# A change to a kernel

A Trainium2 kernel in raw Bass. Each change is traced through the code before it is run; then its result is given, and at the end why.

## The inputs

From the reference program:

~~~python
kernel_name = 'mk_flamingo_gated_d1_seqx_r8_d154a9'
~~~

The reference program's inputs, by name, type and shape:

~~~text
x: float32 [8, 128, 512]
ctx_4096: float32 [8, 128, 512]
mask_1x1xSxS2_bk0: bool [1, 1, 128, 128]
g_xattn: float32 [1]
g_ffn: float32 [1]
L0_xattn_Wq: float32 [512, 4096]
L0_xattn_Wk: float32 [512, 1024]
L0_xattn_Wv: float32 [512, 1024]
L0_xattn_Wo: float32 [4096, 512]
L0_ffn_gate_qweight: int32 [64, 1376]
L0_ffn_gate_scales: float16 [4, 1376]
L0_ffn_gate_zeros: int32 [4, 172]
L0_ffn_up_qweight: int32 [64, 1376]
L0_ffn_up_scales: float16 [4, 1376]
L0_ffn_up_zeros: int32 [4, 172]
L0_ffn_down_qweight: int32 [172, 512]
L0_ffn_down_scales: float16 [11, 512]
L0_ffn_down_zeros: int32 [11, 64]
~~~

## The kernel

This version passes the check below. Parts that the changes do not touch are left out, as marked.

~~~python
from contextlib import ExitStack
import numpy as np
import concourse.bass as bass
from concourse import mybir
ALU = mybir.AluOpType
ACT = mybir.ActivationFunctionType
F32 = mybir.dt.float32
F32R = mybir.dt.float32r
F16 = mybir.dt.float16
U32 = mybir.dt.uint32
U8 = mybir.dt.uint8
AX_X = mybir.AxisListType.X
P = 128
B = 8
T = 128
C = 512
KT = C // P
KV = 8
# ... lines 19 to 21 left out
SLOTS = KV * B
INTER = 1376
NT = 11
LAST = INTER - (NT - 1) * P
PACK = 8
WORDS = C // PACK
HALF = B // 2
ATTN_MULT = 0.08838834764831845
MAX_ATTN = 30.0
# ... lines 31 to 37 left out
TAIL = SLOTS - B
AHEAD = HALF
SHIFT = TAIL + 2
def wait(eng, s, n):
    if not isinstance(n, int) or n > 0:
        eng.wait_ge(s, n)
def split_matmul(nc, out, w_hi, w_lo, m_hi, m_lo, first, last):
    nc.tensor.matmul(out, w_hi, m_hi, start=first, stop=False)
    nc.tensor.matmul(out, w_hi, m_lo, start=False, stop=False)
    return nc.tensor.matmul(out, w_lo, m_hi, start=False, stop=last)
def flamingo_block(nc, x, ctx_in, mask, g_xattn, g_ffn, Wq, Wk, Wv, Wo,
                   gate_q, gate_s, gate_z, up_q, up_s, up_z, down_q, down_s, down_z,
                   cos_sin_t, nibble, out):
    with ExitStack() as here:
# ... lines 52 to 54 left out
        def sb(name, shape, dt):
            offset = at[0]
            at[0] += (int(np.prod(shape[1:])) * BYTES[dt] + 31) // 32 * 32
            return over(name, shape, dt, offset)
        def ps(name, shape):
            return here.enter_context(nc.psum_tensor(name, shape, F32))
        def sem(name):
            return here.enter_context(nc.semaphore(name))
        acc = sb("acc", [P, B, C], F32)
        xT_hi = sb("xT_hi", [P, KT, B, T], F32R)
        xT_lo = sb("xT_lo", [P, KT, B, T], F32R)
        def split_buffers(name, shape):
            hi = sb(f"{name}_hi", shape, F32R)
            raw = over(f"{name}_raw", shape, F32, at[0])
            lo = sb(f"{name}_lo", shape, F32R)
# ... lines 70 to 88 left out
        kT_hi = sb("kT_hi", [P, 2, HALF, T], F32R)
        kT_lo = sb("kT_lo", [P, 2, HALF, T], F32R)
# ... lines 91 to 95 left out
        qT_hi, qT_lo = zip(*[(sb(f"qT_hi{half}", [P, HALF, HG, T], F32R), sb(f"qT_lo{half}", [P, HALF, HG, T], F32R))
                             for half in range(2)])
        q_sin = sb("q_sin", [P, HALF * T], F32)
        k_sin = sb("k_sin", [P, HALF * T], F32)
        share = sb("share", [P, C], F32)
        stats = sb("stats", [P, B, 6], F32)
# ... lines 102 to 107 stand in the diff
        table_load = sb("table_load", [P, 1], F32)
        nib = sb("nib", [P, 1 + PACK], U32)
        k_tab = sb("k_tab", [P, 2, T], F32)
# ... lines 111 to 135 left out
        up_hi = over("up_hi", [P, 2, KT, P], F32R, wo_at[0] + 2 * C * 4)
        up_lo = over("up_lo", [P, 2, KT, P], F32R, wo_at[0] + 4 * C * 4)
# ... lines 138 to 140 left out
        later_sum = over("later_sum", [P, 2, C], F32, q_at)
        gate_sum = over("gate_sum", [P, 2, C], F32, q_at + 2 * C * 4)
        xn2t = over("xn2t", [P, 2, C], F32, q_at + 4 * C * 4)
        silu = over("silu", [P, 2, C], F32, q_at + 8 * C * 4)
        inner = over("inner", [P, 2, C], F32, q_at + 10 * C * 4)
        h_hi = over("h_hi", [P, 2, C], F32R, q_at + 12 * C * 4)
        h_lo = over("h_lo", [P, 2, C], F32R, q_at + 14 * C * 4)
        y16 = over("y16", [P, 2, C], F16, wq_at)
        kept_hi = over("kept_hi", [P, NT * C], F32R, wo_at[1])
        kept_lo = over("kept_lo", [P, NT * C], F32R, wo_at[1] + NT * C * 4)
# ... lines 151 to 162 left out
        ps_u = [bank_kv[:], ps_s[:]]
# ... lines 164 to 195 left out
        tot_done, inverted, norm_done = sem("tot_done"), sem("inverted"), sem("norm_done")
        p_turned, p_summed, r_spread, fold_done = sem("p_turned"), sem("p_summed"), sem("r_spread"), sem("fold_done")
        a_rounded, a_split, o_done, acc_done = sem("a_rounded"), sem("a_split"), sem("o_done"), sem("acc_done")
# ... lines 199 to 204 stand in the diff
        scaled, w_rounded, w_split = sem("scaled"), sem("w_rounded"), sem("w_split")
        ld_gate_s, gate_s_done = sem("ld_gate_s"), sem("gate_s_done")
        group_done, even_scaled, odd_scaled, gate_summed = (sem("group_done"), sem("even_scaled"), sem("odd_scaled"),
                                                            sem("gate_summed"))
        gate_centred = sem("gate_centred")
        up_done, silu_done, inner_done = sem("up_done"), sem("silu_done"), sem("inner_done")
        inner_rounded, inner_split = sem("inner_rounded"), sem("inner_split")
# ... lines 212 to 220 stand in the diff
            for n in range(8, NT + 1):
                step(0, n)
        def parts_of(s):
# ... lines 224 to 234 left out
        def q_of(s):
            return [s + AHEAD] if 0 <= s and s + AHEAD < SLOTS else []
        def k_of(s):
            return [(s + 2) // HALF] if s >= 0 and (s + 2) % HALF == 0 and (s + 2) // HALF < 2 * KV else []
        def v_of(s):
            return [B * p + b for p in range(KV // 2) for b in range(B) if 2 * B * p + V_AT[b] == s] if s >= 0 else []
# ... lines 241 to 247 stand in the diff
        wq_v = Wq.rearrange("(k p) n -> p k n", p=P)
        wk_v = Wk.rearrange("(k p) n -> p k n", p=P)
        wv_v = Wv.rearrange("(k p) n -> p k n", p=P)
        wo_v = Wo.rearrange("(h p) n -> p h n", p=P)
        with nc.Block() as block:
            @block.sync
            def _(sp):
                def load_wq(g, h):
                    if g > 0:
                        sp.wait_ge(q_done, (g - 1) * B + HALF + h + 1)
# ... lines 258 to 327 left out
                def load_q(pair, n):
                    m = pair * 2 + n
                    par = n % 2
                    cols, rows = (LAST, LAST) if isinstance(pair, int) and n == NT - 1 else (P, P)
# ... lines 332 to 338 left out
                def load_zs(pair, n):
                    m = pair * 2 + n
                    par = n % 2
                    cols = LAST if isinstance(pair, int) and n == NT - 1 else P
# ... lines 343 to 374 left out
            def _(pool):
# ... lines 376 to 447 left out
                def invert_std2(b):
                    pool.wait_ge(var2, b + 1)
                    nc.gpsimd.tensor_tensor(rstd[:, b, :], rstd[:, b, :], minus_half[:], ALU.pow).then_inc(rstd2, 1)
                def scale(pair, n):
                    m, par = pair * 2 + n, n % 2
                    wait(pool, centred, m + 1)
                    nc.gpsimd.tensor_tensor(w_full[:, par], w_full[:, par], scales[:, par, :, :], ALU.mult).then_inc(scaled, 1)
                def rest(pair, n):
                    m, par = pair * 2 + n, n % 2
                    wait(pool, w_rounded, m + 1)
                    nc.gpsimd.tensor_tensor(up_lo[:, par].rearrange("p k c -> p (k c)"), w_full[:, par, 0, :],
                                            up_hi[:, par].rearrange("p k c -> p (k c)").bitcast(F32), ALU.subtract)
# ... lines 460 to 470 stand in the diff
                    nc.gpsimd.tensor_tensor(p_lo[:], probs[:, s % 2, :], p_hi[:].bitcast(F32),
                                            ALU.subtract).then_inc(p_split, 1)
                def a_rest(s):
                    pool.wait_ge(a_rounded, s + 1)
                    nc.gpsimd.tensor_tensor(aT_lo[:], attn[:], aT_hi[:].bitcast(F32), ALU.subtract).then_inc(a_split, 1)
                def add_share(s):
                    b = s % B
                    pool.wait_ge(share_scaled, s - TAIL + 1)
                    nc.gpsimd.tensor_tensor(acc[:, b, :], acc[:, b, :], share[:], ALU.add).then_inc(acc_done, 1)
                def slot(s):
                    if runs(s - 1) and s - 1 >= SHIFT:
                        p_rest(s - 1)
                    if runs(s - 2):
                        a_rest(s - 2)
                    if TAIL <= s - 3 < SLOTS - 1:
                        add_share(s - 3)
# ... lines 487 to 494 left out
                    if s >= TAIL + 3:
                        invert_std2(s - TAIL - 3)
                    if s == TAIL + 4:
# ... lines 498 to 511 stand in the diff
                    if run:
                        add_groups(pair, n, 1)
                    if not isinstance(pair, int) or n + 2 < NT:
                        scale(pair, n + 2)
                steps(pool, step)
            @block.scalar
            def _(act):
                def round_w(kind, g, part):
                    if kind == "wq":
                        act.wait_ge(ld_wq[part], (g + 1) * 16)
                        if g > 0:
                            act.wait_ge(q_done, (g - 1) * B + HALF + part + 1)
                        nc.scalar.copy(wq_hi[part][:], wq_raw[part][:]).then_inc(wq_rounded, 1)
                    elif kind == "wk":
                        act.wait_ge(ld_wk, (g + 1) * 16)
                        wait(act, k_done, 2 * g)
                        nc.scalar.copy(wk_hi[:], wk_raw[:]).then_inc(wk_rounded, 1)
# ... lines 529 to 602 left out
                nc.scalar.activation(tgates[:], gates[:], ACT.Tanh).then_inc(tg_done, 1)
                round_q(2)
                turn_q(3)
                prep_x(6)
                prep_x(7)
# ... lines 608 to 631 stand in the diff
                    nc.scalar.copy(p_hi[:], probs[:, s % 2, :]).then_inc(p_rounded, 1)
                def round_a(s):
                    act.wait_ge(norm_done, s + 1)
                    wait(act, o_done, s)
                    nc.scalar.copy(aT_hi[:], attn[:]).then_inc(a_rounded, 1)
                def cap_and_exp(s):
                    act.wait_ge(s_done, s + 1)
                    nc.scalar.activation(ps_s[:], ps_s[:], ACT.Tanh, scale=ATTN_MULT / MAX_ATTN).then_inc(tanh_done, 1)
# ... lines 640 to 642 left out
                    nc.scalar.activation(probs[:, s % 2, :], ps_s[:], ACT.Exp,
                                         scale=MAX_ATTN).then_inc(exp_done, 1)
                def scale_share(s):
                    act.wait_ge(o_done, s + 1)
                    act.wait_ge(acc_done, s)
                    nc.scalar.activation(share[:], ps_o[:], ACT.Copy, scale=tgates[:, 0:1]).then_inc(share_scaled, 1)
                def slot(s):
# ... lines 650 to 659 left out
                    if s < 2:
                        prep_ctx(HALF + 2 * s)
                        prep_ctx(HALF + 2 * s + 1)
# ... lines 663 to 669 left out
                        turn_k(kj)
                    if runs(s):
# ... lines 672 to 731 stand in the diff
                    act.wait_ge(down_done, b + 1)
                    wait(act, sum_done, b - 1)
                    nc.scalar.copy(y16[:, b % 2, :], ps_d[b % 4][:]).then_inc(y_done, 1)
            @block.vector
            def _(dve):
                def norm_moments(b):
                    dve.wait_ge(ld_x[b], 16)
                    nc.vector.bn_stats(stats[:, b, :], acc[:, b, :]).then_inc(stats_done, 1)
                    dve.wait_ge(stats_done, b + 1)
                    nc.vector.bn_aggr(moments[:, b, :], stats[:, b, :]).then_inc(moments_done, 1)
                def norm_var(part):
                    bs = NORM_PARTS[part]
                    dve.wait_ge(moments_done, bs.stop)
                    nc.vector.tensor_scalar(rstd[:, bs, :], moments[:, bs, 1:2], EPS, None, ALU.add).then_inc(var_done, 1)
                def norm_apply(b):
                    dve.wait_ge(rstd_done, b // 2 + 1 if b < HALF else 3)
# ... lines 748 to 858 left out
                def unpack(pair, n, parts=range(2)):
                    m, par = pair * 2 + n, n % 2
                    q = packed[par][:].rearrange("p i c -> p (i c)")
                    if 0 in parts:
                        wait(dve, ld_q[par], (pair + n // 2 + 1) * (Q_LOADS * 16))
                        nc.vector.tensor_scalar(q, q, nib[:, 0:1], 15, ALU.logical_shift_right,
                                                ALU.bitwise_and).then_inc(unpacked, 1)
                    if 1 in parts:
# ... lines 867 to 873 stand in the diff
                        nc.vector.scalar_tensor_tensor(out=w_full[:, par].rearrange("p i c -> p (i c)"), in0=q[:, C:3 * C],
                                                       scalar=1.0, in1=zeros[:, par, C:3 * C], op0=ALU.subtract,
                                                       op1=ALU.subtract).then_inc(centred, 1)
                def unpack_zeros():
# ... lines 878 to 883 left out
                    dve.wait_ge(zero_step, 1)
                    nc.vector.tensor_scalar(flat, flat, 15, None, ALU.bitwise_and).then_inc(zero_step, 1)
# ... lines 886 to 896 stand in the diff
                                                   op1=ALU.add).then_inc(odd_scaled, 1)
                def moments2_of(b):
                    dve.wait_ge(acc_done, TAIL + b + 1)
                    nc.vector.bn_stats(stats[:, b, :], acc[:, b, :]).then_inc(stats2, 1)
# ... lines 901 to 906 stand in the diff
                    wait(dve, prep2_T, b - 1)
                    nc.vector.tensor_scalar(xn2t[:, b % 2, :], acc[:, b, :], moments[:, b, 0:1], rstd[:, b, :],
                                            ALU.subtract, ALU.mult).then_inc(xn2, 1)
                def norm2_lo(b):
                    dve.wait_ge(prep2_hi, b + 1)
                    nc.vector.tensor_tensor(xT_lo[:, :, b, :], by_k(norm2_banks[b]), xT_hi[:, :, b, :].bitcast(F32),
                                            ALU.subtract).then_inc(prep2_lo, 1)
                def sum_p(s):
                    dve.wait_ge(masked, s + 1)
                    wait(dve, norm_done, s)
                    nc.vector.transpose(r_tot[:], probs[:, s % 2, :]).then_inc(p_turned, 1)
                    dve.wait_ge(p_turned, s + 1)
                    wait(dve, tot_done, s)
                    nc.vector.reduce_sum(partial[:], r_tot[:].rearrange("p (c e) -> p c e", e=32), AX_X).then_inc(p_summed, 1)
                def p_rest(s):
                    dve.wait_ge(p_rounded, s + 1)
                    nc.vector.tensor_tensor(p_lo[:], probs[:, s % 2, :], p_hi[:].bitcast(F32),
                                            ALU.subtract).then_inc(p_split, 1)
                def normalise(s):
                    dve.wait_ge(tot_done, s + 1)
                    wait(dve, norm_done, s)
                    nc.vector.reciprocal(r_small[:], ps_tot[:, 0:GC // 32]).then_inc(inverted, 1)
                    dve.wait_ge(inverted, s + 1)
                    nc.vector.transpose(r_tot[:].rearrange("p (c e) -> p c e", e=32),
                                        r_small[:].unsqueeze(2).to_broadcast([P, GC // 32, 32])).then_inc(r_spread, 1)
                    dve.wait_ge(r_spread, s + 1)
                    dve.wait_ge(pv_done, s + 1)
                    wait(dve, a_split, s)
                    nc.vector.tensor_tensor(attn[:], ps_pv[:], r_tot[:], ALU.mult).then_inc(norm_done, 1)
                def add_o(s):
                    dve.wait_ge(o_done, s + 1)
                    wait(dve, acc_done, s)
# ... lines 939 to 944 stand in the diff
                    for n in q_of(s - 1):
# ... lines 946 to 957 stand in the diff
                        ctx_rest(HALF + 2 * s)
                        ctx_rest(HALF + 2 * s + 1)
                    if runs(s - 3) and s - 3 < TAIL:
                        add_o(s - 3)
# ... lines 962 to 964 left out
                        v_rest(v)
                    for kj in k_of(s - 1):
# ... lines 967 to 986 stand in the diff
                        dve.wait_ge(o_done, TAIL)
                        dve.wait_ge(v_done, KV // 2 * B)
                        unpack(0, 0, (1,))
                    if s == TAIL + 5:
                        unpack(0, 1, (0,))
                    if s == TAIL + 6:
# ... lines 993 to 1051 stand in the diff
                    nc.vector.scalar_tensor_tensor(out=acc[:, b, :], in0=y16[:, b % 2, :], scalar=tgates[:, 1:2],
                                                   in1=acc[:, b, :], op0=ALU.mult, op1=ALU.add).then_inc(sum_done, 1)
            @block.tensor
            def _(pe):
                pe.wait_ge(id_done, 1)
                def prep(b):
                    pe.wait_ge(xn_done, b + 1)
                    wait(pe, x_lo, b - 2)
                    for i in range(KT):
                        mm = nc.tensor.transpose(x_banks[b % 3][:, i * T:(i + 1) * T], xn[:, b % 2, i * P:(i + 1) * P], ident[:])
                    mm.then_inc(x_T, 1)
                def make_q(n):
                    g, half, h = q_job(n)
                    pe.wait_ge(wq_split, g * HG + h + 1)
                    if h == 0 and g == 0:
                        pe.wait_ge(x_lo, (half + 1) * HALF)
                    wait(pe, q_split, n - 1)
                    for k in range(KT):
                        mm = split_matmul(nc, q_banks[n % 2], wq_hi[h][:, k, :], wq_lo[h][:, k, :],
                                          four(xT_hi, k, half), four(xT_lo, k, half), k == 0, k == KT - 1)
                    mm.then_inc(q_done, 1)
                def make_k(kj):
# ... lines 1074 to 1079 left out
                    for k in range(KT):
                        mm = split_matmul(nc, bank_kv[:], wk_hi[:, k, :], wk_lo[:, k, :],
                                          four(cT_hi, k, half), four(cT_lo, k, half), k == 0, k == KT - 1)
                    mm.then_inc(k_done, 1)
                def make_v(v):
# ... lines 1085 to 1089 left out
                    for k in range(KT):
                        mm = split_matmul(nc, v_bank, cT_hi[:, k, b, :], cT_lo[:, k, b, :],
# ... lines 1092 to 1101 left out
                def weigh(s):
                    g, b = s // B, s % B
                    if s == 0:
                        pe.wait_ge(fold_done, 2)
                    pe.wait_ge(v_split, g // 2 * B + b + 1)
                    pe.wait_ge(p_split, s + 1)
                    wait(pe, norm_done, s)
                    pe.wait_ge(p_summed, s + 1)
                    nc.tensor.matmul(ps_tot[:, 0:GC // 32], fold[:], partial[:], start=True, stop=True).then_inc(tot_done, 1)
                    split_matmul(nc, ps_pv[:], v_hi[:, b, g % 2, :], v_lo[:, b, g % 2, :], p_hi[:], p_lo[:],
                                 True, True).then_inc(pv_done, 1)
                def project(s):
                    wp = s // B % 2
# ... lines 1115 to 1137 stand in the diff
                def step(pair, n):
                    wait(pe, gate_centred, pair * 2 + n + 1)
                    wait(pe, w_split, pair * 2 + n + 1)
                    for half in range(2):
                        gate_up(pair, n, half)
                def norm2_T(b):
                    pe.wait_ge(xn2, b + 1)
                    if b < B - 2:
                        wait(pe, prep2_lo, b - 1 if b < HALF + 1 else b)
                    for i in range(KT):
                        mm = nc.tensor.transpose(norm2_banks[b][:, i * T:(i + 1) * T], xn2t[:, b % 2, i * P:(i + 1) * P], ident[:])
                    mm.then_inc(prep2_T, 1)
                def down_first(pair, n, start):
# ... lines 1151 to 1157 stand in the diff
                                          wd_hi[0:rows, bass.ds(m * C, C)], wd_lo[0:rows, bass.ds(m * C, C)], start, last)
                        if last:
                            mm.then_inc(down_done, 1)
                    return mm
# ... lines 1162 to 1180 left out
                def slot(s):
# ... lines 1182 to 1187 left out
                    if runs(s):
                        if s == 0:
                            pe.wait_ge(tab_done, 2)
# ... lines 1191 to 1215 stand in the diff
                        step(i, n + 2)
                        down_first(i, n + 1, False).then_inc(first_down, 1)
                step(0, NT - 1)
                down_first(0, NT - 2, False).then_inc(first_down, 1)
                down_first(0, NT - 1, False)
                for b in range(HALF, B):
                    pe.wait_ge(inner_split, 2 * NT)
                    pe.wait_ge(y_done, b - HALF + 1)
                    for n in range(NT):
                        rows = LAST if n == NT - 1 else P
                        at = n * C + (b - HALF) * T
                        mm = split_matmul(nc, ps_d[b % 4][:], kept_hi[0:rows, at:at + T], kept_lo[0:rows, at:at + T],
                                          wd_hi[0:rows, n * C:(n + 1) * C], wd_lo[0:rows, n * C:(n + 1) * C],
                                          n == 0, n == NT - 1)
                    mm.then_inc(down_done, 1)
# ... lines 1231 to 1238 left out
def nibble_table():
    rows = np.arange(P)[:, None] % PACK * 4
# ... lines 1241 to 1274 left out
~~~

## The check

Each version is built for the chip and then run in the instruction-level simulator with its race detector on. The run must end, and the outputs must be finite and agree with the reference within bounds. A version can fail by a data race, a semaphore race, a deadlock, NaN or inf, wrong values, a read of memory that it has not written, or a refusal by the build. The simulator fills memory that was never written with NaN and refuses most reads of bytes that still belong to an earlier tile.

## Change 1, to the kernel above

~~~diff
--- before.py
+++ after.py
@@ -102,6 +102,7 @@
         moments = sb("moments", [P, B, 2], F32)
         rstd = sb("rstd", [P, B, 1], F32)
         minus_half = sb("minus_half", [P, 1], F32)
+        minus_mean = sb("minus_mean", [P, B, 1], F32)
         ident = sb("ident", [P, P], F32)
         gates = sb("gates", [P, 2], F32)
         tgates = sb("tgates", [P, 2], F32)
@@ -199,6 +200,7 @@
         share_scaled = sem("share_scaled")
         ld_nib, ld_q, ld_zs = sem("ld_nib"), [sem("ld_q0"), sem("ld_q1")], [sem("ld_zs0"), sem("ld_zs1")]
         stats2, moments2, var2, rstd2, xn2 = sem("stats2"), sem("moments2"), sem("var2"), sem("rstd2"), sem("xn2")
+        mean2, x2_centred = sem("mean2"), sem("x2_centred")
         prep2_T, prep2_hi, prep2_lo = sem("prep2_T"), sem("prep2_hi"), sem("prep2_lo")
         unpacked, centred = sem("unpacked"), sem("centred")
         words_clear, ld_words, zero_step, zero_stored = sem("words_clear"), sem("ld_words"), sem("zero_step"), sem("zero_stored")
@@ -212,9 +214,13 @@
         first_down, down_done, y_done, sum_done, stored = (sem("first_down"), sem("down_done"), sem("y_done"),
                                                            sem("sum_done"), sem("stored"))
         Q_LOADS, ZS_LOADS = 2 * KT + 1, 5
+        def turn(pair, n, half):
+            return 2 * half + n if isinstance(pair, int) and pair == 0 and n < 2 else 4 * pair + 2 * n + half
+        def side(pair, n, half):
+            return n if isinstance(pair, int) and pair == 0 and n < 2 else half
+        def units(pair, n):
+            return 3 + n if isinstance(pair, int) and pair == 0 and 0 <= n < 2 else 4 * pair + 2 * n + 2
         def steps(eng, step):
-            step(0, 0)
-            step(0, 1)
             with eng.Fori(1, 4) as i:
                 for n in range(2):
                     step(i, n)
@@ -241,7 +247,7 @@
         def q_job(n):
             return n // B, n % B // HALF, n % HALF
         def all_slots(slot):
-            for s in range(SLOTS + 2):
+            for s in range(SLOTS):
                 slot(s)
         def runs(s):
             return 0 <= s < SLOTS
@@ -460,11 +466,10 @@
                     nc.gpsimd.tensor_tensor(wd_lo[:, bass.ds(m * C, C)], w_full[:, par, 1, :],
                                             wd_hi[:, bass.ds(m * C, C)].bitcast(F32), ALU.subtract).then_inc(w_split, 1)
                 def add_groups(pair, n, half):
-                    m = pair * 2 + n
                     rows = LAST if isinstance(pair, int) and n == NT - 1 else P
-                    wait(pool, odd_scaled, 4 * m + 2 * half + 2)
-                    wait(pool, silu_done, 2 * m + half - 1)
-                    nc.gpsimd.tensor_tensor(gate_sum[0:rows, half, :], later_sum[0:rows, 0, :], later_sum[0:rows, 1, :],
+                    wait(pool, odd_scaled, 2 * turn(pair, n, half) + 2)
+                    wait(pool, silu_done, turn(pair, n, half) - 1)
+                    nc.gpsimd.tensor_tensor(gate_sum[0:rows, side(pair, n, half), :], later_sum[0:rows, 0, :], later_sum[0:rows, 1, :],
                                             ALU.add).then_inc(gate_summed, 1)
                 def p_rest(s):
                     pool.wait_ge(p_rounded, s + 1)
@@ -498,14 +503,28 @@
                         scale(0, 0)
                     if s == TAIL + 6:
                         rest(0, 0)
-                    if s == TAIL + 9:
-                        add_groups(0, 0, 0)
-                        invert_std2(7)
+                    if s == TAIL + 7:
                         scale(0, 1)
                 all_slots(slot)
+                a_rest(SLOTS - 2)
+                p_rest(SLOTS - 1)
+                add_share(SLOTS - 3)
+                invert_std2(5)
+                rest(0, 1)
+                add_share(SLOTS - 2)
+                a_rest(SLOTS - 1)
+                invert_std2(6)
+                add_groups(0, 0, 0)
+                invert_std2(7)
+                add_groups(0, 1, 0)
+                add_groups(0, 0, 1)
+                scale(0, 2)
+                rest(0, 2)
+                add_groups(0, 1, 1)
+                scale(0, 3)
                 def step(pair, n):
                     run = not isinstance(pair, int) or n < NT
-                    if run and not (isinstance(pair, int) and n == 0):
+                    if run:
                         add_groups(pair, n, 0)
                     if not isinstance(pair, int) or n + 1 < NT:
                         rest(pair, n + 1)
@@ -608,24 +627,34 @@
                 round_q(3)
                 def round_ffn(pair, n):
                     m, par = pair * 2 + n, n % 2
-                    wait(act, odd_scaled, 4 * (m - 1))
+                    wait(act, odd_scaled, 2 * units(pair, n - 2))
                     nc.scalar.copy(gate_s32[:, par, :], gate_s16[:, bass.ds(m, 1), :].rearrange("p m k -> p (m k)")
                                    ).then_inc(gate_s_done, 1)
                     wait(act, scaled, m + 1)
-                    wait(act, up_done, 2 * (m - 1))
+                    wait(act, up_done, units(pair, n - 2))
                     nc.scalar.copy(up_hi[:, par].rearrange("p k c -> p (k c)"), w_full[:, par, 0, :])
                     nc.scalar.copy(wd_hi[:, bass.ds(m * C, C)], w_full[:, par, 1, :]).then_inc(w_rounded, 1)
                 def scale_even(pair, n, half, k):
                     m = pair * 2 + n
                     rows = LAST if isinstance(pair, int) and n == NT - 1 else P
                     wait(act, gate_s_done, m + 1)
-                    wait(act, group_done, 8 * m + 4 * half + k + 1)
-                    wait(act, odd_scaled, 4 * m + 2 * half + k // 2 - 1)
+                    wait(act, group_done, 4 * turn(pair, n, half) + k + 1)
+                    wait(act, odd_scaled, 2 * turn(pair, n, half) + k // 2 - 1)
                     nc.scalar.activation(first_sum[0:rows, k // 2, :], ps_g[0][0:rows, :], ACT.Copy,
                                          scale=gate_s32[0:rows, n % 2, k:k + 1]).then_inc(even_scaled, 1)
                 def norm2_hi(b):
                     act.wait_ge(prep2_T, b + 1)
                     nc.scalar.copy(xT_hi[:, :, b, :], by_k(norm2_banks[b])).then_inc(prep2_hi, 1)
+                def centre2(b):
+                    act.wait_ge(mean2, b + 1)
+                    wait(act, prep2_T, b - 1)
+                    nc.scalar.activation(xn2t[:, b % 2, :], acc[:, b, :], ACT.Identity,
+                                         bias=minus_mean[:, b, :]).then_inc(x2_centred, 1)
+                def scale2(b):
+                    act.wait_ge(rstd2, b + 1)
+                    act.wait_ge(x2_centred, b + 1)
+                    nc.scalar.activation(xn2t[:, b % 2, :], xn2t[:, b % 2, :], ACT.Copy,
+                                         scale=rstd[:, b, :]).then_inc(xn2, 1)
                 def round_p(s):
                     act.wait_ge(masked, s + 1)
                     wait(act, pv_done, s)
@@ -672,60 +701,78 @@
                         cap_and_exp(s)
                     for n in q_of(s):
                         round_q(n)
-                    if s == TAIL + 8:
-                        scale_even(0, 0, 0, 0)
-                    if s == TAIL + 9:
-                        scale_even(0, 0, 0, 2)
                     if s >= TAIL + 4:
                         norm2_hi(s - TAIL - 4)
+                    if s >= TAIL + 3:
+                        centre2(s - TAIL - 3)
+                        scale2(s - TAIL - 3)
                     if s == TAIL + 5:
                         act.wait_ge(ld_gate_s, 16)
                         act.wait_ge(o_done, TAIL)
                         act.wait_ge(k_done, 2 * KV)
                         round_ffn(0, 0)
-                    if s == TAIL + 9:
-                        nc.scalar.activation(table_load[:], gates[:, 0:1], ACT.Silu)
-                        norm2_hi(6)
                 all_slots(slot)
-                norm2_hi(7)
                 def round_inner(pair, n, half):
                     m = pair * 2 + n
                     rows = LAST if isinstance(pair, int) and n == NT - 1 else P
-                    wait(act, inner_done, 2 * m + half + 1)
+                    wait(act, inner_done, turn(pair, n, half) + 1)
                     if half == 0:
                         wait(act, first_down, m - 1)
                         dst = h_hi[0:rows, n % 2, :]
                     else:
                         dst = kept_hi[0:rows, bass.ds(m * C, C)]
-                    nc.scalar.copy(dst, inner[0:rows, half, :]).then_inc(inner_rounded, 1)
+                    nc.scalar.copy(dst, inner[0:rows, side(pair, n, half), :]).then_inc(inner_rounded, 1)
                 def make_silu(pair, n, half):
-                    m = pair * 2 + n
+                    sd = side(pair, n, half)
                     rows = LAST if isinstance(pair, int) and n == NT - 1 else P
-                    wait(act, gate_summed, 2 * m + half + 1)
-                    wait(act, inner_done, 2 * m + half - 1)
-                    nc.scalar.activation(silu[0:rows, half, :], gate_sum[0:rows, half, :], ACT.Silu).then_inc(silu_done, 1)
+                    wait(act, gate_summed, turn(pair, n, half) + 1)
+                    wait(act, inner_done, turn(pair, n, half) - 1)
+                    nc.scalar.activation(silu[0:rows, sd, :], gate_sum[0:rows, sd, :], ACT.Silu).then_inc(silu_done, 1)
+                round_a(SLOTS - 2)
+                round_p(SLOTS - 1)
+                scale_share(SLOTS - 3)
+                norm2_hi(4)
+                nc.scalar.activation(table_load[:], gates[:, 0:1], ACT.Silu)
+                round_ffn(0, 1)
+                centre2(5)
+                scale2(5)
+                scale_share(SLOTS - 2)
+                round_a(SLOTS - 1)
+                scale_even(0, 0, 0, 0)
+                norm2_hi(5)
+                scale_even(0, 0, 0, 2)
+                centre2(6)
+                scale2(6)
+                make_silu(0, 0, 0)
+                norm2_hi(6)
+                scale_even(0, 1, 0, 0)
+                round_inner(0, 0, 0)
+                scale_even(0, 1, 0, 2)
+                norm2_hi(7)
+                make_silu(0, 1, 0)
+                scale_even(0, 0, 1, 0)
+                round_inner(0, 1, 0)
+                scale_even(0, 0, 1, 2)
+                make_silu(0, 0, 1)
+                round_ffn(0, 2)
+                scale_even(0, 1, 1, 0)
+                round_inner(0, 0, 1)
+                scale_even(0, 1, 1, 2)
+                make_silu(0, 1, 1)
                 def step(pair, n):
-                    first = isinstance(pair, int) and n == 0
                     run = not isinstance(pair, int) or n < NT
-                    second = isinstance(pair, int) and n == 1
-                    if run and not first and not second:
+                    if run:
                         scale_even(pair, n, 0, 0)
-                    if not first:
-                        round_inner(pair, n - 1, 1)
-                    if run and not first:
+                    round_inner(pair, n - 1, 1)
+                    if run:
                         scale_even(pair, n, 0, 2)
-                    if first or second:
-                        scale_even(pair, n, 1, 0)
                     if not isinstance(pair, int) or n + 1 < NT:
                         round_ffn(pair, n + 1)
-                    if run and not first and not second:
+                    if run:
                         scale_even(pair, n, 1, 0)
-                    if run:
                         make_silu(pair, n, 0)
                         scale_even(pair, n, 1, 2)
                         round_inner(pair, n, 0)
-                        if first:
-                            scale_even(pair, 1, 0, 0)
                         make_silu(pair, n, 1)
                 steps(act, step)
                 for b in range(B):
@@ -867,7 +914,7 @@
                         wait(dve, unpacked, m + 1)
                         wait(dve, ld_zs[par], (pair + n // 2 + 1) * (ZS_LOADS * 16))
                         wait(dve, w_split, m - 1)
-                        wait(dve, up_done, 2 * (m - 1))
+                        wait(dve, up_done, units(pair, n - 2))
                         nc.vector.scalar_tensor_tensor(out=gate_int[:, par].rearrange("p k c -> p (k c)"), in0=q[:, 0:C],
                                                        scalar=1.0, in1=zeros[:, par, 0:C], op0=ALU.subtract,
                                                        op1=ALU.subtract).then_inc(gate_centred, 1)
@@ -886,11 +933,10 @@
                     dve.wait_ge(zero_step, 2)
                     nc.vector.tensor_copy(zero_bytes[:].rearrange("p i b -> p (i b)"), flat).then_inc(zero_step, 1)
                 def scale_odd(pair, n, half, k):
-                    m = pair * 2 + n
                     rows = LAST if isinstance(pair, int) and n == NT - 1 else P
-                    wait(dve, group_done, 8 * m + 4 * half + k + 1)
-                    wait(dve, even_scaled, 4 * m + 2 * half + k // 2 + 1)
-                    wait(dve, gate_summed, 2 * m + half)
+                    wait(dve, group_done, 4 * turn(pair, n, half) + k + 1)
+                    wait(dve, even_scaled, 2 * turn(pair, n, half) + k // 2 + 1)
+                    wait(dve, gate_summed, turn(pair, n, half))
                     nc.vector.scalar_tensor_tensor(out=later_sum[0:rows, k // 2, :], in0=ps_g[1][0:rows, :],
                                                    scalar=gate_s32[0:rows, n % 2, k:k + 1],
                                                    in1=first_sum[0:rows, k // 2, :], op0=ALU.mult,
@@ -901,6 +947,8 @@
                     dve.wait_ge(stats2, b + 1)
                     nc.vector.bn_aggr(moments[:, b, :], stats[:, b, :]).then_inc(moments2, 1)
                     dve.wait_ge(moments2, b + 1)
+                    if b < B - 1:
+                        nc.vector.tensor_scalar(minus_mean[:, b, :], moments[:, b, 0:1], -1.0, None, ALU.mult).then_inc(mean2, 1)
                     nc.vector.tensor_scalar(rstd[:, b, :], moments[:, b, 1:2], EPS, None, ALU.add).then_inc(var2, 1)
                 def norm2_apply(b):
                     dve.wait_ge(rstd2, b + 1)
@@ -939,6 +987,24 @@
                     nc.vector.scalar_tensor_tensor(out=acc[:, s % B, :], in0=ps_o[:], scalar=tgates[:, 0:1],
                                                    in1=acc[:, s % B, :], op0=ALU.mult,
                                                    op1=ALU.add).then_inc(acc_done, 1)
+                def make_inner(pair, n, half):
+                    t, sd = turn(pair, n, half), side(pair, n, half)
+                    rows = LAST if isinstance(pair, int) and n == NT - 1 else P
+                    wait(dve, silu_done, t + 1)
+                    wait(dve, up_done, t + 1)
+                    wait(dve, inner_split, t - 1)
+                    nc.vector.tensor_tensor(inner[0:rows, sd, :], ps_u[sd][0:rows, :], silu[0:rows, sd, :],
+                                            ALU.mult).then_inc(inner_done, 1)
+                def inner_rest(pair, n, half):
+                    m = pair * 2 + n
+                    rows = LAST if isinstance(pair, int) and n == NT - 1 else P
+                    wait(dve, inner_rounded, turn(pair, n, half) + 1)
+                    if half == 0:
+                        lo, hi = h_lo[0:rows, n % 2, :], h_hi[0:rows, n % 2, :]
+                    else:
+                        lo, hi = kept_lo[0:rows, bass.ds(m * C, C)], kept_hi[0:rows, bass.ds(m * C, C)]
+                    nc.vector.tensor_tensor(lo, inner[0:rows, side(pair, n, half), :], hi.bitcast(F32),
+                                            ALU.subtract).then_inc(inner_split, 1)
                 def slot(s):
                     if runs(s - 1):
                         sum_p(s - 1)
@@ -946,12 +1012,8 @@
                         q_rest(n)
                     for kj in k_of(s - 1):
                         add_k(kj)
-                    if s >= TAIL + 4:
-                        norm2_apply(s - TAIL - 4)
-                    if TAIL + 5 <= s < TAIL + 9:
+                    if s >= TAIL + 5:
                         norm2_lo(s - TAIL - 5)
-                    if s == TAIL + 9:
-                        scale_odd(0, 0, 0, 3)
                     if runs(s - 1) and s - 1 < SHIFT:
                         p_rest(s - 1)
                     if s < 2:
@@ -967,20 +1029,12 @@
                         k_rest(kj)
                     for kj in k_of(s):
                         cos_k(kj)
-                    if s == TAIL + 9:
-                        norm2_lo(5)
-                    if s >= TAIL + 3 and s != TAIL + 8:
+                    if s >= TAIL + 3:
                         moments2_of(s - TAIL - 3)
-                    if s == TAIL + 9:
-                        norm2_apply(6)
                     if runs(s - 1):
                         normalise(s - 1)
                     for n in q_of(s):
                         add_q(n)
-                    if s == TAIL + 8:
-                        scale_odd(0, 0, 0, 1)
-                        moments2_of(5)
-                        norm2_lo(4)
                     if s == TAIL + 3:
                         unpack(0, 0, (0,))
                     if s == TAIL + 4:
@@ -993,59 +1047,55 @@
                         unpack(0, 1, (1,))
                     if s == 2:
                         unpack_zeros()
-                    if s == TAIL + 9:
-                        add_o(SLOTS - 1)
-                        moments2_of(7)
-                        norm2_lo(6)
                 all_slots(slot)
+                sum_p(SLOTS - 1)
+                norm2_lo(3)
+                moments2_of(5)
+                normalise(SLOTS - 1)
+                norm2_lo(4)
+                scale_odd(0, 0, 0, 1)
+                moments2_of(6)
+                scale_odd(0, 0, 0, 3)
+                norm2_lo(5)
+                make_inner(0, 0, 0)
+                add_o(SLOTS - 1)
+                moments2_of(7)
+                norm2_lo(6)
                 norm2_apply(7)
+                scale_odd(0, 1, 0, 1)
+                inner_rest(0, 0, 0)
+                scale_odd(0, 1, 0, 3)
                 norm2_lo(7)
-                def make_inner(pair, n, half):
-                    m = pair * 2 + n
-                    rows = LAST if isinstance(pair, int) and n == NT - 1 else P
-                    wait(dve, silu_done, 2 * m + half + 1)
-                    wait(dve, up_done, 2 * m + half + 1)
-                    wait(dve, inner_split, 2 * m + half - 1)
-                    nc.vector.tensor_tensor(inner[0:rows, half, :], ps_u[half][0:rows, :], silu[0:rows, half, :],
-                                            ALU.mult).then_inc(inner_done, 1)
-                def inner_rest(pair, n, half):
-                    m = pair * 2 + n
-                    rows = LAST if isinstance(pair, int) and n == NT - 1 else P
-                    wait(dve, inner_rounded, 2 * m + half + 1)
-                    if half == 0:
-                        lo, hi = h_lo[0:rows, n % 2, :], h_hi[0:rows, n % 2, :]
-                    else:
-                        lo, hi = kept_lo[0:rows, bass.ds(m * C, C)], kept_hi[0:rows, bass.ds(m * C, C)]
-                    nc.vector.tensor_tensor(lo, inner[0:rows, half, :], hi.bitcast(F32),
-                                            ALU.subtract).then_inc(inner_split, 1)
+                make_inner(0, 1, 0)
+                unpack(0, 2, (0,))
+                scale_odd(0, 0, 1, 1)
+                inner_rest(0, 1, 0)
+                scale_odd(0, 0, 1, 3)
+                unpack(0, 2, (1,))
+                make_inner(0, 0, 1)
+                scale_odd(0, 1, 1, 1)
+                inner_rest(0, 0, 1)
+                scale_odd(0, 1, 1, 3)
+                make_inner(0, 1, 1)
+                unpack(0, 3)
                 def step(pair, n):
-                    first = isinstance(pair, int) and n == 0
                     run = not isinstance(pair, int) or n < NT
                     ahead = not isinstance(pair, int) or n + 2 < NT
-                    second = isinstance(pair, int) and n == 1
-                    if run and not first and not second:
+                    if run:
                         scale_odd(pair, n, 0, 1)
-                    if second:
-                        scale_odd(pair, n, 0, 3)
                     if ahead:
                         unpack(pair, n + 2, (0,))
-                    if not first:
-                        inner_rest(pair, n - 1, 1)
-                    if run and not first and not second:
+                    inner_rest(pair, n - 1, 1)
+                    if run:
                         scale_odd(pair, n, 0, 3)
-                    if run:
                         scale_odd(pair, n, 1, 1)
                         make_inner(pair, n, 0)
                         scale_odd(pair, n, 1, 3)
                         inner_rest(pair, n, 0)
-                    if first:
-                        scale_odd(pair, 1, 0, 1)
-                    elif ahead:
+                    if ahead:
                         unpack(pair, n + 2, (1,))
                     if run:
                         make_inner(pair, n, 1)
-                    if first:
-                        unpack(pair, n + 2, (1,))
                 steps(dve, step)
                 for b in range(B):
                     dve.wait_ge(y_done, b + 1)
@@ -1115,23 +1165,26 @@
                     if s % B == 0:
                         pe.wait_ge(wo_split, (s // B + 1) * HG)
                     pe.wait_ge(a_split, s + 1)
-                    wait(pe, acc_done, s)
+                    if s > TAIL:
+                        pe.wait_ge(share_scaled, s - TAIL)
+                    else:
+                        wait(pe, acc_done, s)
                     for h in range(HG):
                         mm = split_matmul(nc, ps_o[:], aT_hi[:, h * T:(h + 1) * T], aT_lo[:, h * T:(h + 1) * T],
                                           wo_hi[wp][:, h, :], wo_lo[wp][:, h, :], h == 0, h == HG - 1)
                     mm.then_inc(o_done, 1)
-                def gate_up(pair, n, half, groups=range(KT)):
-                    m, par = pair * 2 + n, n % 2
+                def gate_up(pair, n, half):
+                    par = n % 2
                     cols = LAST if isinstance(pair, int) and n == NT - 1 else P
-                    for k in groups:
-                        wait(pe, (even_scaled, odd_scaled)[k % 2], 4 * m + 2 * half + k // 2)
+                    for k in range(KT):
+                        wait(pe, (even_scaled, odd_scaled)[k % 2], 2 * turn(pair, n, half) + k // 2)
                         bank = ps_g[k % 2][0:cols, :]
                         w = gate_int[:, par, k, 0:cols]
                         nc.tensor.matmul(bank, w, four(xT_hi, k, half), start=True, stop=False)
                         nc.tensor.matmul(bank, w, four(xT_lo, k, half), start=False, stop=True).then_inc(group_done, 1)
                         if k == 0:
-                            wait(pe, inner_done, 2 * m + half - 1)
-                        mm = split_matmul(nc, ps_u[half][0:cols, :], up_hi[:, par, k, 0:cols], up_lo[:, par, k, 0:cols],
+                            wait(pe, inner_done, turn(pair, n, half) - 1)
+                        mm = split_matmul(nc, ps_u[side(pair, n, half)][0:cols, :], up_hi[:, par, k, 0:cols], up_lo[:, par, k, 0:cols],
                                           four(xT_hi, k, half), four(xT_lo, k, half), k == 0, k == KT - 1)
                         if k == KT - 1:
                             mm.then_inc(up_done, 1)
@@ -1151,7 +1204,7 @@
                     m, par = pair * 2 + n, n % 2
                     rows = LAST if isinstance(pair, int) and n == NT - 1 else P
                     last = isinstance(pair, int) and n == NT - 1
-                    wait(pe, inner_split, 2 * m + 1)
+                    wait(pe, inner_split, turn(pair, n, 0) + 1)
                     for b in range(HALF):
                         mm = split_matmul(nc, ps_d[b][:], h_hi[0:rows, par, b * T:(b + 1) * T],
                                           h_lo[0:rows, par, b * T:(b + 1) * T],
@@ -1191,25 +1244,29 @@
                         score(s)
                     if runs(s - 1):
                         weigh(s - 1)
-                    if s == TAIL + 8:
-                        pe.wait_ge(gate_centred, 1)
-                        pe.wait_ge(w_split, 1)
-                        pe.wait_ge(prep2_lo, HALF)
-                        gate_up(0, 0, 0, (0, 1))
-                    if s == TAIL + 9:
-                        gate_up(0, 0, 0, (2, 3))
                     if s >= TAIL + 4:
                         norm2_T(s - TAIL - 4)
                     if runs(s - 2):
                         project(s - 2)
-                    if s == TAIL + 9:
-                        pe.wait_ge(norm_done, SLOTS)
-                        norm2_T(6)
                 all_slots(slot)
+                project(SLOTS - 2)
+                weigh(SLOTS - 1)
+                norm2_T(4)
+                pe.wait_ge(gate_centred, 1)
+                pe.wait_ge(w_split, 1)
+                pe.wait_ge(prep2_lo, HALF)
+                gate_up(0, 0, 0)
+                norm2_T(5)
+                project(SLOTS - 1)
+                pe.wait_ge(norm_done, SLOTS)
+                norm2_T(6)
+                pe.wait_ge(gate_centred, 2)
+                pe.wait_ge(w_split, 2)
+                gate_up(0, 1, 0)
                 norm2_T(7)
                 pe.wait_ge(prep2_lo, B)
                 gate_up(0, 0, 1)
-                step(0, 1)
+                gate_up(0, 1, 1)
                 down_first(0, 0, True).then_inc(first_down, 1)
                 with pe.Fori(0, 4) as i:
                     for n in range(2):
~~~

### Trace

**Step 1. The hunks in order.**
- New SBUF `minus_mean` [P, 8, 1].
- New semaphores `mean2`, `x2_centred`.
- `turn`, `side`, `units` renumber m = 0, 1 as (0,0,0), (0,1,0), (0,0,1), (0,1,1); `steps` loses its first two steps.
- `all_slots` stops at slot 63 instead of 65.
- Pool: `add_groups` uses turn and side; `scale(0, 1)` moves to slot 63; a written-out tail replaces slots 64, 65 and the first steps.
- ACT: `round_ffn` and `scale_even` counts; `centre2`, `scale2` write `xn2t`; new tail.
- DVE: counts, `minus_mean`, earlier definitions, new tail; `norm2_apply` only for b = 7.
- PE: `project` waits on `share_scaled`; `gate_up` by turn and side; new tail.

**Step 2. Renumbering.** turn gives 0, 1, 2, 3 with sides 0, 1, 0, 1. At m = 2, turn is 4 and side 0, so sides alternate throughout. `ps_u[side]` at turn 2 waits `inner_done >= 1` (turn 0), at turn 3 waits 2, at turn 4 waits 3. `gate_sum` at turn t waits `silu_done >= t-1`, `silu` waits `inner_done >= t-1`, and `inner` waits `inner_split >= t-1`; each covers turn t-2, the last user of that side.

`first_sum[k//2]` waits `odd_scaled >= 2t + k//2 - 1`, exactly the previous odd read of that row. `later_sum` waits `gate_summed >= t`. `ps_g` at the next turn waits 2t of each parity.

**Step 3. units.** For m = 2, `units(0, 0)` is 3: turns 0 to 2 include both halves of m = 0. For m = 3 it is `units(0, 1)` = 4 statically, and `units(i, -1)` = 4 in the loop at i = 1. Middle: i = 2, n = 0, `round_ffn(2, 1)` is m = 5 and waits 8, both halves through m = 3. Last: n = 10 gives `units(0, 8)` = 18, m = 8 finished. For m = 0, 1 the value is not positive and `wait` skips it; there is no earlier user of those halves.

`down_first(i, n + 1)` at i = 0, n = 0 has a register pair, so it waits `inner_split >= 3`, one more than m = 1 requires. `inner_rest(0, 0, 1)` in the DVE tail provides it.

**Step 4. Are removed slots carried over?** Slot 64 held `p_rest(63)`, `a_rest(62)`, `add_share(61)`, `invert_std2(5)`, `sum_p(63)`, `normalise(63)`, `weigh(63)`, `project(62)`; slot 65 held `a_rest(63)`, `add_share(62)`, `invert_std2(6)`, `project(63)`. All reappear in the tails. `masked` is incremented in omitted lines, and whether the sync queue uses `steps` is also unseen; neither can be decided here.

**Step 5. New norm path.** In slots 59 to 63 b = 0 to 4 runs; the tail adds 5 and 6. `mean2` counts 1 to 7 under `if b < B - 1`, so `minus_mean` is written before each `centre2`. `centre2(b)` waits `prep2_T >= b-1`, so transpose b-2 has left that `xn2t` row. `scale2` waits `rstd2` and its own `x2_centred`. Does `acc` reach ACT complete? `mean2` follows `acc_done >= TAIL + b + 1` on DVE.

The activation forms are legal: the Trainium skill's ScalarE page says scale and bias may be per-partition pointers. The first `xn2t` row lies over the old q region from slot 59; ACT has already waited in `cap_and_exp(59)` for `s_done >= 60`. The overlay's exact extent is partly unseen, but the score read is over.

**Step 6. `xn2` now has two writers.** ACT increments for b = 0 to 6 and DVE for b = 7. Could DVE's increment meet the PE's wait for 7? DVE executes `norm2_lo(6)` before `norm2_apply(7)`. It waits `prep2_hi >= 7`, which follows `norm2_T(6)`, which waited `xn2 >= 7`. So the eighth increment cannot start until the seventh was consumed.

**Step 7. `project` and `ps_o`.** `project(57)` waits `share_scaled >= 1`, meaning `scale_share(56)` has read the bank. `project(63)` waits 7, the read by `scale_share(62)`. `share` itself is protected by `act.wait_ge(acc_done, s)`. `add_o(63)` waits `acc_done >= 63`, so increments from pool and DVE stay ordered.

**Step 8. Deadlock walk of the tails.** PE `project(62)` needs `a_rest(62)` and `scale_share(61)`, both early. `weigh(63)` needs `round_p(63)`, `p_rest(63)`, `sum_p(63)`. `norm2_T(4)` needs `xn2 >= 5` (slot 63) and `prep2_lo >= 3` (slot 63). ACT `norm2_hi(4)` frees `round_ffn(0, 1)`; `scaled >= 2` comes from pool slot 63. Pool `rest(0, 1)` follows, then `add_share(62)`.

`gate_up(0,0,0)` k = 2, 3 need one even and one odd scaling. DVE does `norm2_lo(4)` and then the odd one. PE reaches `norm2_T(5)`, ACT does `norm2_hi(5)` and the second even, DVE the second odd. Pool sums, ACT makes silu, DVE inner. `project(63)` gives `add_o(63)`, `moments2_of(7)`, then `norm2_lo(6)` after ACT `norm2_hi(6)`. `invert_std2(7)` stands after `add_groups(0,0,0)`, whose `odd_scaled >= 2` is met.

`gate_up(0,1,0)` passes; `norm2_T(7)` gets `xn2 >= 8`; `norm2_lo(7)` gives `prep2_lo` 8. At turn 2 the up matmul needs `inner_done >= 1`. `unpack(0, 2, (1,))` needs `up_done >= 3`, then `scale(0, 2)`, then ACT `round_ffn(0, 2)` before `scale_even(0,1,1,0)`. DVE passes `make_inner(0,0,1)` once `make_silu(0,0,1)`, which precedes `round_ffn(0, 2)`, has run. The tail ends with `unpack(0, 3)` and `scale(0, 3)`. No cycle closes.

**Step 9. PSUM.** Turn 1 writes `ps_s` before `norm2_T(7)`, and before `prep2_lo >= B`. If bank 6 or 7 of `norm2_banks` were `ps_s`, this would clobber it. That list is unseen. The wait `norm_done, SLOTS` before `norm2_T(6)` fits the `ps_pv` or `ps_tot` bank rather than `ps_s`, whose last reader, `exp` of slot 63, is ordered earlier through `masked` and `p_split`. Banks 4 and 5 already interleaved with turn 0 in the passing order, so they are not `ps_g`.

**Step 10. Overlays under early writes.** `kept_hi` lies over `wo_at[1]`, read by `project(63)`. Its first write, `round_inner(0,0,1)`, follows `inner_done >= 3`, hence `up_done >= 3`, which PE issues after `project(63)`; the TensorE page says matmuls complete in program order. `wd_hi` for m = 1 is written after `norm2_hi(4)`, when every score and weigh has finished.

**Step 11. Weighing.** No printed line fails. The riskiest new access is turn 1 into `ps_s` before the last norm transposes, only partly closed by `pe.wait_ge(norm_done, SLOTS)` beside unseen bank names. The two-engine `xn2` closes with `norm2_lo(6)` ahead of `norm2_apply(7)`. The forecast is a pass; a bank overlap would be the most likely alternative.

Verdict before the run: it passes the check (chance of passing: 77 in 100).

### Result

The version passed the check.

## Why change 1 passed

A near version deadlocked:

~~~text
DeadlockException: Deadlock detected!
simulate(): machine quiescent with 44 timeline(s) still parked — deadlock:
  core 0 I-1096: parked on SemWait { wait: SyncWait { sync_type: semaphore, id: 220, ant_name: Some("centred"), wait_mode: sem_ge_imm, wait_value: Some(3), wait_reg: None }, receive_overhead_ns: 35 }
  core 0 I-2986: parked on SemWait { wait: SyncWait { sync_type: semaphore, id: 232, ant_name: Some("odd_scaled"), wait_mode: sem_ge_imm, wait_value: Some(6), wait_reg: None }, receive_overhead_ns: 8 }
[cut]
~~~

From that version to this one:

~~~diff
--- before.py
+++ after.py
@@ -518,6 +518,6 @@
                 invert_std2(7)
                 add_groups(0, 1, 0)
+                add_groups(0, 0, 1)
                 scale(0, 2)
-                add_groups(0, 0, 1)
                 rest(0, 2)
                 add_groups(0, 1, 1)
@@ -751,9 +751,9 @@
                 norm2_hi(7)
                 make_silu(0, 1, 0)
-                round_ffn(0, 2)
                 scale_even(0, 0, 1, 0)
                 round_inner(0, 1, 0)
                 scale_even(0, 0, 1, 2)
                 make_silu(0, 0, 1)
+                round_ffn(0, 2)
                 scale_even(0, 1, 1, 0)
                 round_inner(0, 0, 1)
@@ -1068,8 +1068,9 @@
                 norm2_lo(7)
                 make_inner(0, 1, 0)
-                unpack(0, 2)
+                unpack(0, 2, (0,))
                 scale_odd(0, 0, 1, 1)
                 inner_rest(0, 1, 0)
                 scale_odd(0, 0, 1, 3)
+                unpack(0, 2, (1,))
                 make_inner(0, 0, 1)
                 scale_odd(0, 1, 1, 1)
@@ -1165,5 +1166,8 @@
                         pe.wait_ge(wo_split, (s // B + 1) * HG)
                     pe.wait_ge(a_split, s + 1)
-                    wait(pe, acc_done, s)
+                    if s > TAIL:
+                        pe.wait_ge(share_scaled, s - TAIL)
+                    else:
+                        wait(pe, acc_done, s)
                     for h in range(HG):
                         mm = split_matmul(nc, ps_o[:], aT_hi[:, h * T:(h + 1) * T], aT_lo[:, h * T:(h + 1) * T],
~~~

The weakest place was the hand-written tail, where m = 2's weights reuse m = 0's buffers and so must wait for the matmuls and scalings of turn 2. The rule is in the code: each engine runs its list in order, so no wait may stand ahead of work that it needs.

`unpack(0, 2, (1,))` waits `up_done` >= `units(0, 0)` = 3, the end of `gate_up(0, 0, 1)`. That pass's k = 3 matmul waits `odd_scaled` >= 2·2 + 1 = 5, which `scale_odd(0, 0, 1, 1)` supplies. The passing DVE list puts both turn-2 odd scalings before the second half of the unpack. ACT likewise issues both turn-2 `scale_even` calls before `round_ffn(0, 2)`, which waits `odd_scaled` >= 6.

The near version had the whole `unpack(0, 2)` before `scale_odd(0, 0, 1, 1)`, and `round_ffn(0, 2)` before `scale_even(0, 0, 1, 0)`. Each closes a cycle. The message fits: `centred` at 3 is Pool's `scale(0, 2)`, starved by the stuck unpack. `odd_scaled` at 6 is likely ACT's `round_ffn(0, 2)`; `add_groups(0, 0, 1)` has the same value, but stood behind the parked `scale(0, 2)`. Moving the Pool call alone would not have freed DVE or ACT; that variant was not run.

The trace in hindsight. The forecast was right. Step 8 decided it: it met `up_done` >= 3 and the `round_ffn(0, 2)` order. It did not spell out that `scale_odd(0, 0, 1, 1)` must precede the unpack because k = 3 needs `odd_scaled` >= 5, nor that `round_ffn(0, 2)` waits for 6. 

Steps 4, 5, 9 and 10 rested on left-out lines: `masked`, the sync queue's use of `steps`, overlay extents, `norm2_banks`. Step 9's inference that banks 4 and 5 "are not `ps_g`" was drawn from the passing order, not from the unseen list. The simulator pass settles these doubts for the check, not for the chip.

To carry over. When loop steps are unrolled by hand into per-engine tails, recompute each buffer-reuse wait such as `up_done` >= 3, and confirm that every call feeding it stands earlier in each engine's own list.
